# A change to a kernel

A Trainium2 kernel in Tile for eight cores. Each change is traced through the code before it is run; then its result is given, and at the end why.

## The reference

~~~python
import numpy as np
import jax
import jax.numpy as jnp
def _softmax(x, axis=-1):
    return jax.nn.softmax(x, axis=axis)
def _gelu(x):
    return jax.nn.gelu(x, approximate=True)
def _silu(x):
    return jax.nn.silu(x)
def _sigmoid(x):
    return jax.nn.sigmoid(x)
def _layernorm(x, axis=-1, eps=1e-05):
    m = jnp.mean(x, axis=axis, keepdims=True)
    v = jnp.var(x, axis=axis, keepdims=True)
    return (x - m) / jnp.sqrt(v + eps)
def _scatter_add(tgt, idx, src, axis=0):
    return tgt.at[idx].add(src)
def _segment_sum(src, seg, n):
    return jax.ops.segment_sum(src, seg, n)
kernel_name = 'mk_adj_resnorm_d2_adj_r2_051084'
def setup_float32(seed: int=0):
    np.random.seed(seed)
    _w = jnp.asarray
    def _rec_inputs():
        import jax
        import jax.numpy as jnp
        _gk = jax.random.key(0)
        x = 7.22e-05 + 1 * jax.random.normal(jax.random.fold_in(_gk, 1), (128, 128, 512), jnp.float32)
        _w = (1.0 + jnp.arange(128, dtype=jnp.float32)) ** (-0.5)
        _w = _w / _w.mean()
        _pij = jnp.clip(0.125 * _w[:, None] * _w[None, :], 0.0, 1.0)
        _a = jax.random.uniform(jax.random.fold_in(_gk, 2), (128, 128, 128)) < _pij
        _a = jnp.logical_or(_a, jnp.swapaxes(_a, -1, -2))
        _a = jnp.logical_or(_a, jnp.eye(128, dtype=bool))
        _af = _a.astype(jnp.float32)
        _af = _af * jax.random.uniform(jax.random.fold_in(_gk, 3), (128, 128, 128), jnp.float32, 0.05, 4.42607)
        adj = _af
        return (x, adj)
    x, adj = _rec_inputs()
    def _L0_gnn_setup():
        import jax, jax.numpy as jnp
        import numpy as np
        NUM_HEADS = 16
        key = jax.random.key(0)
        ks = jax.random.split(key, 7)
        B, N, D = (16, 256, 512)
        return {'x': jax.random.normal(ks[0], (B, N, D), dtype=jnp.float32), 'spatial_encoding': jax.random.normal(ks[1], (B, N, N), dtype=jnp.float32), 'edge_encoding': jax.random.normal(ks[2], (B, N, N), dtype=jnp.float32), 'Wq': jax.random.normal(ks[3], (D, D), dtype=jnp.float32) * D ** (-0.5), 'Wk': jax.random.normal(ks[4], (D, D), dtype=jnp.float32) * D ** (-0.5), 'Wv': jax.random.normal(ks[5], (D, D), dtype=jnp.float32) * D ** (-0.5), 'Wo': jax.random.normal(ks[6], (D, D), dtype=jnp.float32) * D ** (-0.5)}
    _L0_gnn_all = _L0_gnn_setup()
    _L0_gnn_in = {k: v for k, v in _L0_gnn_all.items() if k in ('Wq', 'Wk', 'Wv', 'Wo')}
    del _L0_gnn_all
    def _L1_gnn_setup():
        import jax, jax.numpy as jnp
        import numpy as np
        B, N, H, E = (64, 256, 512, 4)
        BN_EPS = 1e-05
        key = jax.random.key(0)
        ks = jax.random.split(key, 6)
        x = jax.random.normal(ks[0], (B, N, H), dtype=jnp.float32)
        adj = jax.random.uniform(ks[1], (B, N, N), dtype=jnp.float32)
        stdv = 1.0 / np.sqrt(H)
        expert_w = jax.random.uniform(ks[2], (E, H, H), minval=-stdv, maxval=stdv, dtype=jnp.float32)
        r_std = 1.0 / np.sqrt(H)
        router_w = jax.random.uniform(ks[3], (H, E), minval=-r_std, maxval=r_std, dtype=jnp.float32)
        router_b = jax.random.uniform(ks[4], (E,), minval=-r_std, maxval=r_std, dtype=jnp.float32)
        bn_gamma = jnp.ones((E, H), dtype=jnp.float32)
        bn_beta = jnp.zeros((E, H), dtype=jnp.float32)
        return {'x': x, 'adj': adj, 'router_w': router_w, 'router_b': router_b, 'expert_w': expert_w, 'bn_gamma': bn_gamma, 'bn_beta': bn_beta}
    _L1_gnn_all = _L1_gnn_setup()
    _L1_gnn_in = {k: v for k, v in _L1_gnn_all.items() if k in ('router_w', 'router_b', 'expert_w', 'bn_gamma', 'bn_beta')}
    del _L1_gnn_all
    return {'x': x, 'adj': adj, 'L0_gnn_Wq': _L0_gnn_in['Wq'], 'L0_gnn_Wk': _L0_gnn_in['Wk'], 'L0_gnn_Wv': _L0_gnn_in['Wv'], 'L0_gnn_Wo': _L0_gnn_in['Wo'], 'L1_gnn_router_w': _L1_gnn_in['router_w'], 'L1_gnn_router_b': _L1_gnn_in['router_b'], 'L1_gnn_expert_w': _L1_gnn_in['expert_w'], 'L1_gnn_bn_gamma': _L1_gnn_in['bn_gamma'], 'L1_gnn_bn_beta': _L1_gnn_in['bn_beta']}
def reference_float32(x, adj, L0_gnn_Wq, L0_gnn_Wk, L0_gnn_Wv, L0_gnn_Wo, L1_gnn_router_w, L1_gnn_router_b, L1_gnn_expert_w, L1_gnn_bn_gamma, L1_gnn_bn_beta):
    import jax
    import jax.numpy as jnp
    def _L0_gnn_ref(x, spatial_encoding, edge_encoding, Wq, Wk, Wv, Wo):
        import jax, jax.numpy as jnp
        import numpy as np
        NUM_HEADS = 16
        B, N, D = x.shape
        H = NUM_HEADS
        hd = D // H
        scale = D ** (-0.5)
        def split_heads(t):
            return t.reshape(B, N, H, hd).transpose(0, 2, 1, 3)
        q = split_heads(x @ Wq.T)
        k = split_heads(x @ Wk.T)
        v = split_heads(x @ Wv.T)
        bias = (spatial_encoding + edge_encoding)[:, None]
        a = jnp.einsum('bhnd,bhmd->bhnm', q, k) * scale + bias
        row_nonzero = jnp.any(a != 0, axis=-1, keepdims=True)
        a = jnp.where(row_nonzero, a, -jnp.inf)
        p = jax.nn.softmax(a, axis=-1)
        p = jnp.where(jnp.isnan(p), 0.0, p)
        o = jnp.einsum('bhnm,bhmd->bhnd', p, v)
        o = o.transpose(0, 2, 1, 3).reshape(B, N, D)
        return o @ Wo.T
    def _L1_gnn_ref(x, adj, router_w, router_b, expert_w, bn_gamma, bn_beta):
        import jax, jax.numpy as jnp
        import numpy as np
        B, N, H, E = (64, 256, 512, 4)
        BN_EPS = 1e-05
        scores = x.mean(axis=1) @ router_w + router_b
        top1 = jnp.argmax(scores, axis=-1)
        n_exp = expert_w.shape[0]
        W = expert_w[top1]
        support = jnp.einsum('bnh,bhk->bnk', x, W)
        out = jnp.einsum('bnm,bmk->bnk', adj, support)
        s = jax.ops.segment_sum(out.sum(axis=1), top1, num_segments=n_exp)
        ss = jax.ops.segment_sum((out * out).sum(axis=1), top1, num_segments=n_exp)
        cnt = jax.ops.segment_sum(jnp.ones_like(top1, dtype=out.dtype), top1, num_segments=n_exp) * out.shape[1]
        cnt = jnp.maximum(cnt, 1.0)[:, None]
        mean = s / cnt
        var = ss / cnt - mean * mean
        m = mean[top1][:, None, :]
        inv = jax.lax.rsqrt(var[top1][:, None, :] + BN_EPS)
        y = (out - m) * inv * bn_gamma[top1][:, None, :] + bn_beta[top1][:, None, :]
        return jax.nn.relu(y)
    x = _layernorm(x + _L0_gnn_ref(x, adj, adj, L0_gnn_Wq, L0_gnn_Wk, L0_gnn_Wv, L0_gnn_Wo), axis=-1)
    x = _layernorm(x + _L1_gnn_ref(x, adj, L1_gnn_router_w, L1_gnn_router_b, L1_gnn_expert_w, L1_gnn_bn_gamma, L1_gnn_bn_beta), axis=-1)
    return x
_drawn_inputs = setup_float32
def setup_float32(seed=0):
    import zlib
    import numpy as np
    out = dict(_drawn_inputs(seed))
    spreads = {'L1_gnn_bn_gamma': (1.0, 0.2), 'L1_gnn_bn_beta': (0.0, 0.1)}
    factors = {}
    for name, (base, spread) in spreads.items():
        noise = np.random.default_rng([zlib.crc32(name.encode()), seed]).standard_normal(out[name].shape)
        drawn = base * np.exp(spread * noise) if base else spread * noise
        out[name] = jnp.asarray(drawn.astype(out[name].dtype))
    for name, factor in factors.items():
        out[name] = (out[name] * factor).astype(out[name].dtype)
    return out
def setup_inputs():
    return {k: jnp.asarray(v).astype(jnp.bfloat16) for k, v in setup_float32(0).items()}
def reference(**inputs):
    out = reference_float32(**{k: v.astype(jnp.float32) for k, v in inputs.items()})
    return jax.tree.map(lambda v: v.astype(jnp.bfloat16), out)
~~~

## The kernel

This version passes the check below.

~~~python
from contextlib import nullcontext
from concourse import mybir
import concourse.bass as bass
from concourse.masks import make_identity
from concourse.libnrt import PhysicalAddress, logical_to_physical_core_id
from concourse.replica_groups import get_dma_mask_from_physical
F32 = mybir.dt.float32
BF = mybir.dt.bfloat16
I32 = mybir.dt.int32
ACT = mybir.ActivationFunctionType
OP = mybir.AluOpType
AX = mybir.AxisListType
NB = 16
G = 4
NH = 16
HD = 32
D = 512
N = 128
PIECES = (1,) * 16
SCALE = D ** -0.5
GROUPS = [list(range(8))]
def input_shard_spec():
    c = ("core_a", "core_b", "hbm")
    return {"x": (c, None, None), "adj": (c, None, None)}
def kernel(tc, ins, outs):
    nc = tc.nc
    x_d, adj_d, out_d = ins["x"], ins["adj"], outs[0]
    with tc.sbuf_pool(name="per", bufs=1) as per:
        x1 = [per.tile([128, D], BF, name=f"x1_{b}") for b in range(NB)]
        ob = [per.tile([128, D], BF, name=f"ob_{b}") for b in range(NB)]
        ident = per.tile([128, 128], BF, name="ident")
        make_identity(nc, ident[:])
        idx_i = per.tile([128, NB], I32, name="idx_i")
        stat_sb = per.tile([128, 37], F32, name="stat_sb")
        flag = per.tile([1, 1], I32, name="flag")
        gam = per.tile([128, 4, 4], BF, name="gam")
        bet = per.tile([128, 4, 4], BF, name="bet")
        gat = per.tile([128, 8, 37], F32, name="gat")
        eps = per.tile([128, 1], F32, name="eps")
        nc.gpsimd.memset(eps[:], 1e-5)
        nc.gpsimd.memset(stat_sb[:], 0.0)
        for safe in (False, True):
            if safe:
                rv = nc.values_load(flag[0:1, 0:1], min_val=0, max_val=1)
            with tc.If(rv != 0) if safe else nullcontext():
                phase1(tc, nc, ins, x1, ob, ident, idx_i, stat_sb, gam, bet, gat, safe)
                phase2(tc, nc, out_d, x1, ob, ident, idx_i, gam, bet, gat, eps, None if safe else flag)
def phase1(tc, nc, ins, x1, ob, ident, idx_i, stat_sb, gam, bet, gat, safe):
    x_d, adj_d = ins["x"], ins["adj"]
    with (
        tc.sbuf_pool(name="c1", bufs=1) as c1,
        tc.sbuf_pool(name="wk", bufs=2) as wk,
        tc.sbuf_pool(name="sm", bufs=4) as sm,
        tc.psum_pool(name="pw", bufs=7) as pw,
        tc.psum_pool(name="pst", bufs=1) as pst,
    ):
        xs = []
        adj = []
        wn = {}
        wT = {}
        for nm in ("Wq", "Wk", "Wv", "Wo"):
            wn[nm] = c1.tile([128, 4, D], BF, name=f"n{nm}")
            wT[nm] = c1.tile([128, 4, D], BF, name=f"t{nm}")
        ew = c1.tile([128, 4 * 4 * D], BF, name="ew")
        rw = c1.tile([128, 4, 4], BF, name="rw")
        rb = c1.tile([128, 4], BF, name="rb")
        io4 = c1.tile([128, G, 4], F32, name="io4")
        mhalf = c1.tile([128, 1], F32, name="mhalf")
        o128 = c1.tile([128, 1], BF, name="o128")
        ohall = c1.tile([128, NB, 4], BF, name="ohall")
        rbm = c1.tile([128, 4], BF, name="rbm")
        o1 = c1.tile([128, 128], BF, name="o1")
        vt = [c1.tile([128, NH, HD + 1], BF, name=f"v{i}") for i in range(4)]
        adj_all = c1.tile([128, NB, N], BF, name="adj_all")
        def load_x(g):
            t = c1.tile([128, G, D], BF, name=f"x_{g}")
            sl = slice(g * G, g * G + G)
            if g == 0:
                for i in range(G):
                    nc.sync.dma_start(out=t[:, i, :], in_=x_d[i])
            else:
                nc.sync.dma_start(out=t[:], in_=x_d[sl].rearrange("b n d -> n b d"))
            nc.sync.dma_start(out=adj_all[:, sl, :], in_=adj_d[sl].rearrange("b n m -> n b m"))
            for i in range(G):
                xs.append(t[:, i, :])
                adj.append(adj_all[:, g * G + i, :])
        def load_w(nm, eng):
            for c in range(4):
                eng.dma_start(out=wn[nm][:, c, :], in_=ins["L0_gnn_" + nm][c * 128:(c + 1) * 128, :])
        load_w("Wq", nc.scalar)
        load_x(0)
        load_w("Wk", nc.scalar)
        load_x(1)
        load_w("Wv", nc.scalar)
        load_w("Wo", nc.scalar)
        with nc.allow_non_contiguous_dma("small parameter loads"):
            nc.sync.dma_start(out=rw[:], in_=ins["L1_gnn_router_w"].rearrange("(c p) e -> p c e", p=128))
            nc.sync.dma_start(out=rb[:], in_=ins["L1_gnn_router_b"][:].partition_broadcast(128))
        load_x(2)
        load_x(3)
        for e in range(4):
            nc.sync.dma_start(out=ew[:, e * 2048:(e + 1) * 2048].rearrange("p (c k) -> p c k", c=4),
                              in_=ins["L1_gnn_expert_w"][e].rearrange("(c p) k -> p c k", p=128))
        with nc.allow_non_contiguous_dma("small parameter loads"):
            for e in range(4):
                nc.sync.dma_start(out=gam[:, e, :], in_=ins["L1_gnn_bn_gamma"][e].rearrange("(c p) -> p c", p=128))
                nc.sync.dma_start(out=bet[:, e, :], in_=ins["L1_gnn_bn_beta"][e].rearrange("(c p) -> p c", p=128))
        nc.gpsimd.memset(mhalf[:], -0.5)
        nc.gpsimd.memset(o128[:], 1.0 / 128)
        for v in vt:
            nc.gpsimd.memset(v[:, :, HD:HD + 1], 1.0)
        for g in range(G):
            for e in range(4):
                nc.gpsimd.memset(io4[:, g, e:e + 1], float(e - 4))
        nc.gpsimd.memset(o1[:], 1.0)
        nc.gpsimd.tensor_scalar(out=rbm[:], in0=rb[:], scalar1=1.0 / 128, scalar2=None, op0=OP.mult)
        def transpose_w(nm, oc):
            pt = pw.tile([128, 4, 128], BF, name="pt", tag="w")
            for ic in range(4):
                nc.tensor.transpose(pt[:, ic, :], wn[nm][:, oc, ic * 128:(ic + 1) * 128], ident[:])
            nc.vector.tensor_copy(wT[nm][:, :, oc * 128:(oc + 1) * 128], pt[:])
        st = pst.tile([128, 4, 2, 4], F32, name="st")
        aT = c1.tile([128, NB, N], BF, name="aT")
        rsall = c1.tile([128, NB, NH], F32, name="rsall")
        E = c1.tile([128, NB, N], BF, name="E")
        xaT, qT, kT, pt_, ot_, zT_ = {}, {}, {}, {}, {}, {}
        def xT(b):
            g, i = divmod(b, G)
            if i == 0:
                xaT[g] = wk.tile([128, 4, G * N], BF, name="xaT", bufs=3)
            pt = pw.tile([128, 4, N], BF, name="pt", tag="w")
            for c in range(4):
                nc.tensor.transpose(pt[:, c, :], xs[b][:, c * 128:(c + 1) * 128], ident[:])
            nc.vector.tensor_copy(xaT[g][:, :, i * N:(i + 1) * N], pt[:])
        def adjT(g):
            sl = slice(g * G, g * G + G)
            pt = pw.tile([128, G, N], BF, name="pt", tag="w")
            for i in range(G):
                nc.tensor.transpose(pt[:, i, :], adj[g * G + i], ident[:])
            nc.vector.tensor_copy(aT[:, sl, :], pt[:])
            nc.scalar.activation(E[:, sl, :], aT[:, sl, :], ACT.Exp, scale=2.0)
        def qk(g, c, which):
            dst, nm = ((qT, "Wq"), (kT, "Wk"))[which]
            if c == 0:
                dst[g] = wk.tile([128, 4, G * N], BF, name="qT" if which == 0 else "kT")
            pp = pw.tile([128, D], F32, name="pp", tag="w")
            for k in range(4):
                nc.tensor.matmul(pp[:], wT[nm][:, k, c * 128:(c + 1) * 128], xaT[g][:, k, :], start=(k == 0), stop=(k == 3))
            nc.scalar.copy(dst[g][:, c, :], pp[:])
        def vproj(b):
            g, i = divmod(b, G)
            v = vt[b % 4]
            pv = pw.tile([128, D], F32, name="pv", tag="w")
            for k in range(4):
                nc.tensor.matmul(pv[:], xaT[g][:, k, i * N:(i + 1) * N], wT["Wv"][:, k, :], start=(k == 0), stop=(k == 3))
            nc.scalar.copy(v[:, :, 0:HD], pv[:].rearrange("p (h d) -> p h d", h=NH))
        def scores(b):
            g, i = divmod(b, G)
            sl = slice(i * N, (i + 1) * N)
            s4 = [pw.tile([128, 4, N], F32, name=f"s{j}", tag="w") for j in range(4)]
            for c in range(4):
                for j in range(4):
                    pr = slice(32 * j, 32 * j + 32)
                    nc.tensor.matmul(s4[j][:, c, :], kT[g][pr, c, sl], qT[g][pr, c, sl], start=True, stop=True, skip_group_check=True)
            p = pt_[b] = wk.tile([128, NH, N], BF, name="p", bufs=3)
            for j in range(4):
                nc.scalar.activation(p[:, j * 4:j * 4 + 4, :], s4[j][:], ACT.Exp, scale=SCALE)
            for half in range(2):
                hs = slice(half * 8, half * 8 + 8)
                nc.vector.tensor_tensor(out=p[:, hs, :], in0=p[:, hs, :], in1=E[:, b, :].unsqueeze(1).to_broadcast([128, 8, N]), op=OP.mult)
        def pv(b):
            p, v = pt_[b], vt[b % 4]
            ot = ot_[b] = wk.tile([128, NH, HD], BF, name="ot")
            for hf in range(2):
                o = pw.tile([128, 8, HD + 1], F32, name="o", tag="w")
                for q in range(8):
                    h = hf * 8 + q
                    nc.tensor.matmul(o[:, q, :], p[:, (h % 4) * 4 + h // 4, :], v[:, h, :], start=True, stop=True, skip_group_check=True)
                rs = rsall[:, b, hf * 8:hf * 8 + 8].unsqueeze(2)
                nc.vector.reciprocal(rs, o[:, :, HD:HD + 1])
                nc.vector.tensor_tensor(out=ot[:, hf * 8:hf * 8 + 8, :], in0=o[:, :, 0:HD], in1=rs.to_broadcast([128, 8, HD]), op=OP.mult)
        def oTr(b):
            otf = ot_[b][:].rearrange("p h d -> p (h d)")
            po = pw.tile([128, 4, N], BF, name="po", tag="w")
            for c in range(4):
                nc.tensor.transpose(po[:, c, :], otf[:, c * 128:(c + 1) * 128], ident[:])
            oT = ot_[b] = wk.tile([128, 4, N], BF, name="oT")
            nc.vector.tensor_copy(oT[:], po[:])
        def wo_ln(b, act=False, pe_res=False):
            oT = ot_[b]
            pa = pw.tile([128, D], F32, name="pa", tag="w")
            if pe_res:
                nc.tensor.matmul(pa[:], ident[:], xs[b], start=True, stop=False)
            for c in range(4):
                nc.tensor.matmul(pa[:], oT[:, c, :], wT["Wo"][:, c, :], start=(c == 0 and not pe_res), stop=(c == 3))
            if pe_res:
                h_ = pa
            else:
                h_ = wk.tile([128, D], F32, name="h_")
                nc.vector.tensor_tensor(out=h_[:], in0=pa[:], in1=xs[b], op=OP.add)
            bs = sm.tile([128, 6], F32, name="bs")
            nc.vector.bn_stats(bs[:], h_[:])
            mv = sm.tile([128, 2], F32, name="mv")
            nc.vector.bn_aggr(mv[:], bs[:])
            ve = sm.tile([128, 1], F32, name="ve")
            nc.gpsimd.tensor_scalar(out=ve[:], in0=mv[:, 1:2], scalar1=1e-5, scalar2=None, op0=OP.add)
            rstd = sm.tile([128, 1], F32, name="rstd")
            nc.gpsimd.tensor_tensor(out=rstd[:], in0=ve[:], in1=mhalf[:], op=OP.pow)
            if act:
                nm = sm.tile([128, 1], F32, name="nm")
                nc.vector.tensor_scalar(out=nm[:], in0=mv[:, 0:1], scalar1=rstd[:], scalar2=-1.0, op0=OP.mult, op1=OP.mult)
                nc.scalar.activation(x1[b][:], h_[:], ACT.Identity, scale=rstd[:], bias=nm[:])
            else:
                nc.vector.tensor_scalar(out=x1[b][:], in0=h_[:], scalar1=mv[:, 0:1], scalar2=rstd[:], op0=OP.subtract, op1=OP.mult)
        def attn_safe(b):
            g, i = divmod(b, G)
            sl = slice(i * N, (i + 1) * N)
            v = vt[b % 4]
            ot = ot_[b] = wk.tile([128, NH, HD], BF, name="ot")
            a2 = wk.tile([128, N], F32, name="a2", bufs=1)
            nc.vector.tensor_scalar(out=a2[:], in0=adj[b], scalar1=2.0, scalar2=None, op0=OP.mult)
            for j in range(4):
                s4 = pw.tile([128, 4, N], F32, name="s4", tag="w")
                pr = slice(32 * j, 32 * j + 32)
                for c in range(4):
                    nc.tensor.matmul(s4[:, c, :], qT[g][pr, c, sl], kT[g][pr, c, sl], start=True, stop=True, skip_group_check=True)
                lg = wk.tile([128, 4, N], F32, name="lg", bufs=1)
                nc.vector.scalar_tensor_tensor(out=lg[:], in0=s4[:], scalar=SCALE, in1=a2[:].unsqueeze(1).to_broadcast([128, 4, N]),
                                               op0=OP.mult, op1=OP.add)
                mx = sm.tile([128, 4, 1], F32, name="mx_s")
                mn = sm.tile([128, 4, 1], F32, name="mn_s")
                nc.vector.tensor_reduce(out=mx[:], in_=lg[:], axis=AX.X, op=OP.max)
                nc.vector.tensor_reduce(out=mn[:], in_=lg[:], axis=AX.X, op=OP.min)
                nc.vector.tensor_tensor(out=lg[:], in0=lg[:], in1=mx[:].to_broadcast([128, 4, N]), op=OP.subtract)
                nc.vector.tensor_tensor(out=mx[:], in0=mx[:], in1=mn[:], op=OP.subtract)
                nz = sm.tile([128, 4, 1], F32, name="nz_s")
                nc.vector.tensor_scalar(out=nz[:], in0=mn[:], scalar1=0.0, scalar2=None, op0=OP.not_equal)
                nc.vector.tensor_scalar(out=mx[:], in0=mx[:], scalar1=0.0, scalar2=None, op0=OP.not_equal)
                nc.vector.tensor_tensor(out=nz[:], in0=nz[:], in1=mx[:], op=OP.max)
                pe_ = wk.tile([128, 4, N], BF, name="pe_", bufs=1)
                nc.scalar.activation(pe_[:], lg[:], ACT.Exp)
                sr = sm.tile([128, 4, 1], F32, name="sr_s")
                nc.vector.tensor_reduce(out=sr[:], in_=pe_[:], axis=AX.X, op=OP.add)
                nc.vector.reciprocal(sr[:], sr[:])
                nc.vector.tensor_tensor(out=sr[:], in0=sr[:], in1=nz[:], op=OP.mult)
                pT = pw.tile([128, 4, N], BF, name="pT", tag="w")
                for c in range(4):
                    nc.tensor.transpose(pT[:, c, :], pe_[:, c, :], ident[:])
                ps = wk.tile([128, 4, N], BF, name="ps", bufs=1)
                nc.vector.tensor_copy(ps[:], pT[:])
                o = pw.tile([128, 4, HD + 1], F32, name="o_s", tag="w")
                for c in range(4):
                    nc.tensor.matmul(o[:, c, :], ps[:, c, :], v[:, c * 4 + j, :], start=True, stop=True, skip_group_check=True)
                nc.vector.tensor_tensor(out=ot[:].rearrange("p (c j) d -> p j c d", j=4)[:, j], in0=o[:, :, 0:HD], in1=sr[:].to_broadcast([128, 4, HD]), op=OP.mult)
        def guard():
            bad = c1.tile([128, 2, NB * NH], F32, name="bad")
            rf = rsall[:].rearrange("p b h -> p (b h)")
            lo, hi = (1 - 1e-5) / 128, (1 + 1e-5) / 128
            nc.gpsimd.tensor_scalar(out=bad[:, 0, :], in0=rf, scalar1=2.0 ** -100, scalar2=2.0 ** 30, op0=OP.max, op1=OP.min)
            nc.gpsimd.tensor_scalar(out=bad[:, 1, :], in0=rf, scalar1=lo, scalar2=hi, op0=OP.max, op1=OP.min)
            nc.vector.tensor_tensor(out=bad[:, 0, :], in0=bad[:, 0, :], in1=rf, op=OP.not_equal)
            nc.vector.tensor_tensor(out=bad[:, 1, :], in0=bad[:, 1, :], in1=rf, op=OP.is_equal)
            b2 = sm.tile([128, 2], F32, name="b2")
            nc.vector.tensor_reduce(out=b2[:, 0:1], in_=bad[:], axis=AX.XY, op=OP.add)
            nc.vector.tensor_reduce(out=b2[:, 1:2], in_=amx[:], axis=AX.X, op=OP.max)
            nc.vector.tensor_scalar(out=b2[:, 1:2], in0=b2[:, 1:2], scalar1=13.5, scalar2=None, op0=OP.is_gt)
            nc.vector.tensor_tensor(out=b2[:, 0:1], in0=b2[:, 0:1], in1=b2[:, 1:2], op=OP.add)
            pf = pw.tile([1, 1], F32, name="pf", tag="w")
            nc.tensor.matmul(pf[:], b2[:, 0:1], o1f[:, 0:1], start=True, stop=True)
            nc.vector.tensor_copy(stat_sb[0:1, 36:37], pf[:])
        amx = c1.tile([128, NB // G], F32, name="amx")
        o1f = c1.tile([128, 128], F32, name="o1f")
        nc.gpsimd.memset(o1f[:], 1.0)
        def guard_E(g):
            nc.vector.tensor_reduce(out=amx[:, g:g + 1], in_=aT[:, g * G:g * G + G, :].rearrange("p b n -> p (b n)"),
                                    axis=AX.X, op=OP.max, apply_absolute_value=True)
        R = 2
        pr_, xh_ = {}, {}
        def rA(b0):
            pr = pr_[b0] = pw.tile([128, R, 8], F32, name="pr", tag="w")
            for i in range(R):
                for c in range(4):
                    nc.tensor.matmul(pr[:, i, c:c + 1], x1[b0 + i][:, c * 128:(c + 1) * 128], o128[:], start=True, stop=True, skip_group_check=True)
            pd = sm.tile([128, R, 4, 4], F32, name="pd")
            nc.vector.tensor_tensor(out=pd[:], in0=pr[:, :, 0:4].unsqueeze(2).to_broadcast([128, R, 4, 4]),
                                    in1=rw[:].rearrange("p c e -> p e c").unsqueeze(1).to_broadcast([128, R, 4, 4]), op=OP.mult)
            ps = xh_[b0] = sm.tile([128, R, 4], F32, name="ps")
            nc.vector.tensor_reduce(out=ps[:], in_=pd[:], axis=AX.X, op=OP.add)
        def rB(b0):
            pr = pr_[b0]
            nc.tensor.matmul(pr[:, :, 4:8], o1[:], rbm[:].unsqueeze(1).to_broadcast([128, R, 4]), start=True, stop=False, skip_group_check=True)
            nc.tensor.matmul(pr[:, :, 4:8], o1f[:], xh_[b0][:], start=False, stop=True, skip_group_check=True)
            sl = slice(b0, b0 + R)
            mx = sm.tile([128, R, 1], F32, name="mx")
            nc.vector.tensor_reduce(out=mx[:], in_=pr[:, :, 4:8], axis=AX.X, op=OP.max)
            eq = sm.tile([128, R, 4], F32, name="eq")
            nc.vector.tensor_tensor(out=eq[:], in0=pr[:, :, 4:8], in1=mx[:].to_broadcast([128, R, 4]), op=OP.is_ge)
            nc.vector.tensor_tensor(out=eq[:], in0=eq[:], in1=io4[:, 0:R, :], op=OP.mult)
            am = sm.tile([128, R, 1], F32, name="am")
            nc.vector.tensor_reduce(out=am[:], in_=eq[:], axis=AX.X, op=OP.min)
            nc.vector.tensor_scalar(out=idx_i[:, sl], in0=am[:].rearrange("p g o -> p (g o)"), scalar1=4.0, scalar2=3.0, op0=OP.add, op1=OP.min)
            nc.vector.tensor_tensor(out=ohall[:, sl, :], in0=io4[:, 0:R, :], in1=am[:].to_broadcast([128, R, 4]), op=OP.is_equal)
        def router(b0):
            rA(b0)
            rB(b0)
        def zt(b):
            pz = pw.tile([128, 4, N], F32, name="pz", tag="w")
            for c in range(4):
                nc.tensor.matmul(pz[:, c, :], x1[b][:, c * 128:(c + 1) * 128], aT[:, b, :], start=True, stop=True, skip_group_check=True)
            zT_[b] = wk.tile([128, 4, N], BF, name="zT", bufs=13)
            nc.scalar.copy(zT_[b][:], pz[:])
        def moe(b):
            ev = nc.tensor.value_load(idx_i[0:1, b:b + 1], min_val=0, max_val=3)
            pu = pw.tile([128, D], F32, name="pu", tag="w")
            for c in range(4):
                nc.tensor.matmul(pu[:], zT_[b][:, c, :], ew[:, bass.ds(ev * 2048 + c * 512, 512)], start=(c == 0), stop=(c == 3))
            sq = sq_[b] = wk.tile([128, D], BF, name="sq", bufs=7)
            if b < NB - 3:
                nc.scalar.copy(ob[b][:], pu[:])
                nc.scalar.activation(sq[:], ob[b][:], ACT.Square)
            else:
                nc.vector.tensor_copy(ob[b][:], pu[:])
                nc.scalar.activation(sq[:], pu[:], ACT.Square)
        sq_ = {}
        zero = c1.tile([128, 32], BF, name="zero")
        nc.gpsimd.memset(zero[:], 0.0)
        def stats(b):
            if b == 0:
                nc.tensor.matmul(st[:].rearrange("p c t e -> p (c t e)"), ident[:], zero[:], start=True, stop=False, skip_group_check=True)
            for q, src in enumerate((ob[b], sq_[b])):
                for c in range(4):
                    nc.tensor.matmul(st[:, c, q, :], src[:, c * 128:(c + 1) * 128], ohall[:, b, :], start=False, stop=(b == NB - 1),
                                     skip_group_check=True)
        def finish():
            nc.vector.tensor_reduce(out=stat_sb[:, 32:36], in_=ohall[:].rearrange("p b e -> p e b"), axis=AX.X, op=OP.add)
            nc.vector.tensor_copy(stat_sb[:, 0:32].rearrange("p (c t e) -> p c t e", c=4, t=2), st[:])
        def safe_order():
            for nm in ("Wq", "Wk", "Wv", "Wo"):
                for c in range(4):
                    transpose_w(nm, c)
            for g in range(NB // G):
                adjT(g)
                for i in range(G):
                    xT(g * G + i)
                for c in range(4):
                    qk(g, c, 0)
                    qk(g, c, 1)
                for b in range(g * G, g * G + G):
                    vproj(b)
                    attn_safe(b)
                    oTr(b)
                    wo_ln(b)
                    if b % R == R - 1:
                        router(b - R + 1)
                        for a in range(b - R + 1, b + 1):
                            zt(a)
                            moe(a)
                            stats(a)
        def warm(n):
            wz = c1.tile([128, D], BF, name="wz")
            nc.vector.memset(wz[:], 0.0)
            pd = pw.tile([128, D], F32, name="pd", tag="w")
            for _ in range(n):
                nc.tensor.matmul(pd[:], wz[:, 0:128], wz[:], start=True, stop=True, skip_group_check=True)
        def on(f, b, *a):
            if 0 <= b < NB:
                f(b, *a)
        def fast_order():
            warm(8)
            for c in range(4):
                xT(c)
                transpose_w("Wq", c)
            for c in range(4):
                qk(0, c, 0)
                transpose_w("Wk", c)
            for c in range(4):
                qk(0, c, 1)
                transpose_w("Wv", c)
            adjT(0)
            vproj(0)
            for c in range(4):
                transpose_w("Wo", c)
            for b in range(G, 2 * G):
                xT(b)
            LZ, LM = 3, 12
            for t in range(NB - 1):
                g, i = divmod(t, G)
                scores(t)
                if t < NB - G:
                    qk(g + 1, i, 0)
                else:
                    zt(t - LZ)
                    on(stats, t - LM - 1)
                on(wo_ln, t - 2, True)
                on(pv, t - 1)
                on(vproj, t + 1)
                on(xT, t + 2 * G)
                if t < NB - G:
                    qk(g + 1, i, 1)
                else:
                    moe(t - LM)
                if t >= LZ and (t - LZ) % R == R - 1:
                    rA(t - LZ - R + 1)
                if i == 2 and g < 3:
                    adjT(g + 1)
                if t < NB - G:
                    on(zt, t - LZ)
                on(oTr, t - 1)
                if t >= LZ and (t - LZ) % R == R - 1:
                    rB(t - LZ - R + 1)
                if i == 3 or t == 13:
                    guard_E(g)
            scores(15)
            zt(12)
            stats(2)
            wo_ln(13, True)
            pv(14)
            moe(3)
            moe(4)
            stats(3)
            oTr(14)
            pv(15)
            moe(5)
            stats(4)
            wo_ln(14, True, True)
            oTr(15)
            rA(12)
            zt(13)
            moe(6)
            wo_ln(15, True, True)
            rB(12)
            for b in range(7, 9):
                moe(b)
                stats(b - 2)
            zt(14)
            guard()
            for b in range(9, 11):
                moe(b)
                stats(b - 2)
            rA(14)
            zt(15)
            moe(11)
            stats(9)
            rB(14)
            for b in range(12, 16):
                moe(b)
                stats(b - 2)
            stats(14)
            stats(15)
        (safe_order if safe else fast_order)()
        with tc.collective(replica_groups=GROUPS, shared_outs=[gat[:]], sems=1, alternate_barrier_sems=safe) as cc:
            finish()
            inc = cc.remote_dma_broadcast_einops(gat[:], stat_sb[:], remote_sem=cc.sems[0], repeat="R p f -> S p R f")
            cc.wait_inc(cc.sems[0], inc, acquire=[gat[:]])
def phase2(tc, nc, out_d, x1, ob, ident, idx_i, gam, bet, gat, eps, flag):
    with (
        tc.sbuf_pool(name="c2", bufs=1) as c2,
        tc.sbuf_pool(name="land", bufs=1) as lp,
        tc.sbuf_pool(name="w2", bufs=3) as w2,
        tc.psum_pool(name="p2", bufs=1) as p2,
    ):
        land = [lp.tile([128, 7, w, D], BF, name=f"land{j}") for j, w in enumerate(PIECES)]
        evs = [None if b < 2 else nc.vector.value_load(idx_i[0:1, b:b + 1], min_val=0, max_val=3) for b in range(NB)]
        sums = c2.tile([128, 37], F32, name="sums")
        nc.vector.tensor_reduce(out=sums[:], in_=gat[:].rearrange("p r f -> p f r"), axis=AX.X, op=OP.add)
        rc = c2.tile([128, 4], F32, name="rc")
        nc.vector.tensor_scalar(out=rc[:], in0=sums[:, 32:36], scalar1=float(N), scalar2=1.0, op0=OP.mult, op1=OP.max)
        nc.vector.reciprocal(rc[:], rc[:])
        m_ = c2.tile([128, 4, 2, 4], F32, name="m_")
        nc.vector.tensor_tensor(out=m_[:].rearrange("p c t e -> p (c t) e"), in0=sums[:, 0:32].rearrange("p (q e) -> p q e", e=4), in1=rc[:].unsqueeze(1).to_broadcast([128, 8, 4]), op=OP.mult)
        var = c2.tile([128, 4, 4], F32, name="var")
        nc.vector.tensor_tensor(out=var[:], in0=m_[:, :, 0], in1=m_[:, :, 0], op=OP.mult)
        nc.vector.tensor_tensor(out=var[:], in0=m_[:, :, 1], in1=var[:], op=OP.subtract)
        sd = c2.tile([128, 4, 4], F32, name="sd")
        nc.scalar.activation(sd[:], var[:], ACT.Sqrt, bias=eps[:])
        nc.vector.reciprocal(sd[:], sd[:])
        A = c2.tile([128, 4, 4], BF, name="A")
        Bt = c2.tile([128, 4, 4], F32, name="Bt")
        Bb = c2.tile([128, 4, 4], BF, name="Bb")
        nc.vector.tensor_tensor(out=A[:], in0=sd[:], in1=gam[:].rearrange("p e c -> p c e"), op=OP.mult)
        nc.vector.tensor_tensor(out=Bt[:], in0=m_[:, :, 0], in1=A[:], op=OP.mult)
        nc.vector.tensor_tensor(out=Bb[:], in0=bet[:].rearrange("p e c -> p c e"), in1=Bt[:], op=OP.subtract)
        first = []
        for b in range(2):
            ev = nc.tensor.value_load(idx_i[0:1, b:b + 1], min_val=0, max_val=3)
            for src in (A, Bb):
                pt = p2.tile([128, D], F32, name="pt", tag="t", bufs=8)
                for c in range(4):
                    nc.tensor.matmul(pt[:, c * 128:(c + 1) * 128], src[:, c, bass.ds(ev, 1)].to_broadcast([128, 128]), ident[:],
                                     start=True, stop=True, skip_group_check=True)
                first.append(pt)
        if flag is not None:
            nc.vector.tensor_scalar(out=flag[:], in0=sums[0:1, 36:37], scalar1=0.0, scalar2=None, op0=OP.not_equal)
        res = [w2.tile([128, w, D], BF, name=f"res{j}", bufs=1) for j, w in enumerate(PIECES)]
        slot = [(j, i) for j, w in enumerate(PIECES) for i in range(w)]
        def finish_batch(b):
            t = w2.tile([128, D], BF, name="t") if b >= 2 else w2.tile([128, D], BF, name="t0", bufs=1)
            nc.vector.tensor_tensor(out=t[:], in0=ob[b][:], in1=tabs[0][:, bass.ds(evs[b] * D, D)] if b >= 2 else first[2 * b][:], op=OP.mult)
            nc.vector.tensor_tensor(out=t[:], in0=t[:], in1=tabs[1][:, bass.ds(evs[b] * D, D)] if b >= 2 else first[2 * b + 1][:], op=OP.add)
            r = w2.tile([128, D], BF, name="r")
            if b < 2:
                nc.vector.scalar_tensor_tensor(out=r[:], in0=t[:], scalar=0.0, in1=x1[b][:], op0=OP.max, op1=OP.add)
            else:
                y = w2.tile([128, D], BF, name="y")
                nc.scalar.activation(y[:], t[:], ACT.Relu)
                nc.vector.tensor_tensor(out=r[:], in0=y[:], in1=x1[b][:], op=OP.add)
            bs = w2.tile([128, 6], F32, name="bs")
            nc.vector.bn_stats(bs[:], r[:])
            mv = w2.tile([128, 2], F32, name="mv")
            nc.vector.bn_aggr(mv[:], bs[:])
            s2 = w2.tile([128, 1], F32, name="s2")
            nc.scalar.activation(s2[:], mv[:, 1:2], ACT.Sqrt, bias=eps[:])
            nc.vector.reciprocal(s2[:], s2[:])
            j, i = slot[b]
            nc.vector.tensor_scalar(out=res[j][:, i, :], in0=r[:], scalar1=mv[:, 0:1], scalar2=s2[:], op0=OP.subtract, op1=OP.mult)
        tabs = []
        finish_batch(0)
        for q, src in enumerate((A, Bb)):
            tab = c2.tile([128, 4 * D], BF, name=f"tab{q}")
            for e in range(4):
                pt = p2.tile([128, D], F32, name="pt", tag="t", bufs=8)
                for c in range(4):
                    nc.tensor.matmul(pt[:, c * 128:(c + 1) * 128], src[:, c, e:e + 1].to_broadcast([128, 128]), ident[:],
                                     start=True, stop=True, skip_group_check=True)
                nc.scalar.copy(tab[:, e * D:(e + 1) * D], pt[:])
            tabs.append(tab)
        for b in range(1, NB):
            finish_batch(b)
        n_p = len(PIECES)
        with tc.collective(replica_groups=GROUPS, shared_outs=[l[:] for l in land], sems=n_p) as cc:
            for arm in tc.SwitchCoreId([mybir.EngineType.Pool, mybir.EngineType.SP], n=256):
                rank = arm.logical % 8
                base = arm.logical - rank
                if rank == 0:
                    cc.wait_entry_barrier(synchronizes=[l[:] for l in land])
                    b0 = 0
                    for j, w in enumerate(PIECES):
                        tot = 0
                        for r_ in range(1, 8):
                            sp = logical_to_physical_core_id(base + r_, arm.node_id_4)
                            tot += bin(get_dma_mask_from_physical(sp, arm.pa.phys)).count("1")
                        cc.wait_inc(cc.sems[j], tot, acquire=[land[j][:]])
                        nc.sync.dma_start(out=out_d[b0:b0 + w].rearrange("b n d -> n b d"), in_=res[j][:])
                        assert w == 1
                        nc.sync.dma_start(out=out_d[:].rearrange("(r b) n d -> n r b d", b=NB)[:, 1:8, b0, :], in_=land[j][:, :, 0, :])
                        b0 += w
                else:
                    t_ = PhysicalAddress.from_phys(logical_to_physical_core_id(base, arm.node_id_4), arm.node_id_4)
                    mask = get_dma_mask_from_physical(arm.pa.phys, t_.phys)
                    for j in range(n_p):
                        cc.remote_dma(land[j][:, rank - 1], res[j][:], remote_sem=cc.sems[j], pid=t_.pnc,
                                      routing_id=t_.rid, dma_engine_mask=mask)
~~~

## The check

Each version is built for the chip and then run in the instruction-level simulator with its race detector on. The run must end, and the outputs must be finite and agree with the reference within bounds. A version can fail by a data race, a semaphore race, a deadlock, NaN or inf, wrong values, a read of memory that it has not written, or a refusal by the build. The simulator fills memory that was never written with NaN and refuses most reads of bytes that still belong to an earlier tile. Tile gives a tile its slot at its first write; tiles of one tag take their slots in the order in which the code first writes them, while other ready work may be reordered; a deadlock over slots is found when the kernel is built. The race detector takes semaphore waits and drains, with what follows from them, as order. Queue order serves between TensorE's matmuls and transposes, except in the row-tile case below; on another engine it does not order a compute instruction's write after an earlier compute instruction's read, whatever the distance. It also counts as data races, when nothing orders them, two engines on one PSUM bank and 32-partition quadrant, reads included; two matmuls from different row tiles of one tiling mode into one bank and quadrant; and two Pool instructions in which different Q7 cores both read or both write the same 16 partitions, the cores being counted from each operand's start partition. A wait on an engine's compute instruction covers its earlier compute instructions. Most reads of SBUF or PSUM bytes last written under another tensor's name are refused, padding included.

## Change 1, to the kernel above

~~~diff
--- before.py
+++ after.py
@@ -51,8 +51,7 @@
         tc.sbuf_pool(name="c1", bufs=1) as c1,
         tc.sbuf_pool(name="wk", bufs=2) as wk,
         tc.sbuf_pool(name="sm", bufs=4) as sm,
-        tc.psum_pool(name="pw", bufs=7) as pw,
-        tc.psum_pool(name="pst", bufs=1) as pst,
+        tc.psum_pool(name="pw", bufs=8) as pw,
     ):
         xs = []
         adj = []
@@ -119,7 +118,6 @@
             for ic in range(4):
                 nc.tensor.transpose(pt[:, ic, :], wn[nm][:, oc, ic * 128:(ic + 1) * 128], ident[:])
             nc.vector.tensor_copy(wT[nm][:, :, oc * 128:(oc + 1) * 128], pt[:])
-        st = pst.tile([128, 4, 2, 4], F32, name="st")
         aT = c1.tile([128, NB, N], BF, name="aT")
         rsall = c1.tile([128, NB, NH], F32, name="rsall")
         E = c1.tile([128, NB, N], BF, name="E")
@@ -170,7 +168,7 @@
                 nc.vector.tensor_tensor(out=p[:, hs, :], in0=p[:, hs, :], in1=E[:, b, :].unsqueeze(1).to_broadcast([128, 8, N]), op=OP.mult)
         def pv(b):
             p, v = pt_[b], vt[b % 4]
-            ot = ot_[b] = wk.tile([128, NH, HD], BF, name="ot")
+            ot = ot_[b] = wk.tile([128, NH, HD], BF, name="ot", bufs=3)
             for hf in range(2):
                 o = pw.tile([128, 8, HD + 1], F32, name="o", tag="w")
                 for q in range(8):
@@ -216,7 +214,7 @@
             g, i = divmod(b, G)
             sl = slice(i * N, (i + 1) * N)
             v = vt[b % 4]
-            ot = ot_[b] = wk.tile([128, NH, HD], BF, name="ot")
+            ot = ot_[b] = wk.tile([128, NH, HD], BF, name="ot", bufs=3)
             a2 = wk.tile([128, N], F32, name="a2", bufs=1)
             nc.vector.tensor_scalar(out=a2[:], in0=adj[b], scalar1=2.0, scalar2=None, op0=OP.mult)
             for j in range(4):
@@ -275,9 +273,9 @@
             nc.vector.tensor_reduce(out=amx[:, g:g + 1], in_=aT[:, g * G:g * G + G, :].rearrange("p b n -> p (b n)"),
                                     axis=AX.X, op=OP.max, apply_absolute_value=True)
         R = 2
-        pr_, xh_ = {}, {}
+        xh_ = {}
         def rA(b0):
-            pr = pr_[b0] = pw.tile([128, R, 8], F32, name="pr", tag="w")
+            pr = pw.tile([128, R, 4], F32, name="pr", tag="w")
             for i in range(R):
                 for c in range(4):
                     nc.tensor.matmul(pr[:, i, c:c + 1], x1[b0 + i][:, c * 128:(c + 1) * 128], o128[:], start=True, stop=True, skip_group_check=True)
@@ -287,14 +285,14 @@
             ps = xh_[b0] = sm.tile([128, R, 4], F32, name="ps")
             nc.vector.tensor_reduce(out=ps[:], in_=pd[:], axis=AX.X, op=OP.add)
         def rB(b0):
-            pr = pr_[b0]
-            nc.tensor.matmul(pr[:, :, 4:8], o1[:], rbm[:].unsqueeze(1).to_broadcast([128, R, 4]), start=True, stop=False, skip_group_check=True)
-            nc.tensor.matmul(pr[:, :, 4:8], o1f[:], xh_[b0][:], start=False, stop=True, skip_group_check=True)
+            pr = pw.tile([128, R, 4], F32, name="ps_", tag="w")
+            nc.tensor.matmul(pr[:], o1[:], rbm[:].unsqueeze(1).to_broadcast([128, R, 4]), start=True, stop=False, skip_group_check=True)
+            nc.tensor.matmul(pr[:], o1f[:], xh_[b0][:], start=False, stop=True, skip_group_check=True)
             sl = slice(b0, b0 + R)
             mx = sm.tile([128, R, 1], F32, name="mx")
-            nc.vector.tensor_reduce(out=mx[:], in_=pr[:, :, 4:8], axis=AX.X, op=OP.max)
+            nc.vector.tensor_reduce(out=mx[:], in_=pr[:], axis=AX.X, op=OP.max)
             eq = sm.tile([128, R, 4], F32, name="eq")
-            nc.vector.tensor_tensor(out=eq[:], in0=pr[:, :, 4:8], in1=mx[:].to_broadcast([128, R, 4]), op=OP.is_ge)
+            nc.vector.tensor_tensor(out=eq[:], in0=pr[:], in1=mx[:].to_broadcast([128, R, 4]), op=OP.is_ge)
             nc.vector.tensor_tensor(out=eq[:], in0=eq[:], in1=io4[:, 0:R, :], op=OP.mult)
             am = sm.tile([128, R, 1], F32, name="am")
             nc.vector.tensor_reduce(out=am[:], in_=eq[:], axis=AX.X, op=OP.min)
@@ -322,18 +320,19 @@
                 nc.vector.tensor_copy(ob[b][:], pu[:])
                 nc.scalar.activation(sq[:], pu[:], ACT.Square)
         sq_ = {}
-        zero = c1.tile([128, 32], BF, name="zero")
-        nc.gpsimd.memset(zero[:], 0.0)
         def stats(b):
+            st = pw.tile([128, 4, 2, 4], F32, name="st", tag="w")
+            for q, src in enumerate((ob[b], sq_[b])):
+                for c in range(4):
+                    nc.tensor.matmul(st[:, c, q, :], src[:, c * 128:(c + 1) * 128], ohall[:, b, :], start=True, stop=True, skip_group_check=True)
+            acc = stat_sb[:, 0:32]
+            sf = st[:].rearrange("p c t e -> p (c t e)")
             if b == 0:
-                nc.tensor.matmul(st[:].rearrange("p c t e -> p (c t e)"), ident[:], zero[:], start=True, stop=False, skip_group_check=True)
-            for q, src in enumerate((ob[b], sq_[b])):
-                for c in range(4):
-                    nc.tensor.matmul(st[:, c, q, :], src[:, c * 128:(c + 1) * 128], ohall[:, b, :], start=False, stop=(b == NB - 1),
-                                     skip_group_check=True)
+                nc.vector.tensor_copy(acc, sf)
+            else:
+                nc.vector.tensor_tensor(out=acc, in0=acc, in1=sf, op=OP.add)
         def finish():
             nc.vector.tensor_reduce(out=stat_sb[:, 32:36], in_=ohall[:].rearrange("p b e -> p e b"), axis=AX.X, op=OP.add)
-            nc.vector.tensor_copy(stat_sb[:, 0:32].rearrange("p (c t e) -> p c t e", c=4, t=2), st[:])
         def safe_order():
             for nm in ("Wq", "Wk", "Wv", "Wo"):
                 for c in range(4):
@@ -390,43 +389,45 @@
                     qk(g + 1, i, 0)
                 else:
                     zt(t - LZ)
-                    on(stats, t - LM - 1)
-                on(wo_ln, t - 2, True)
+                on(oTr, t - 2)
                 on(pv, t - 1)
                 on(vproj, t + 1)
                 on(xT, t + 2 * G)
+                on(wo_ln, t - 2, True)
                 if t < NB - G:
                     qk(g + 1, i, 1)
                 else:
                     moe(t - LM)
+                    on(stats, t - LM - 1)
                 if t >= LZ and (t - LZ) % R == R - 1:
                     rA(t - LZ - R + 1)
                 if i == 2 and g < 3:
                     adjT(g + 1)
                 if t < NB - G:
                     on(zt, t - LZ)
-                on(oTr, t - 1)
                 if t >= LZ and (t - LZ) % R == R - 1:
                     rB(t - LZ - R + 1)
                 if i == 3 or t == 13:
                     guard_E(g)
             scores(15)
             zt(12)
+            oTr(13)
+            pv(14)
+            moe(3)
             stats(2)
             wo_ln(13, True)
-            pv(14)
-            moe(3)
+            oTr(14)
             moe(4)
+            pv(15)
             stats(3)
-            oTr(14)
-            pv(15)
+            wo_ln(14, True, True)
             moe(5)
-            stats(4)
-            wo_ln(14, True, True)
             oTr(15)
             rA(12)
             zt(13)
             moe(6)
+            stats(4)
+            stats(5)
             wo_ln(15, True, True)
             rB(12)
             for b in range(7, 9):
~~~

### Trace

1. The diff, in order.
- Pools: `pw` goes from 7 to 8 slots; pool `pst` and the persistent `st` go.
- `ot` (tag in `wk`) goes from 2 to 3 slots in `pv` and `attn_safe`.
- `rA`/`rB`: `pr_` goes; `pr` becomes [128,2,4] in `rA`, and `rB` takes its own tile `ps_`, tag `w`.
- `stats`: each call takes its own `st` in tag `w` and starts fresh; VectorE copies (b == 0) or adds it into `stat_sb[:, 0:32]`. `zero` goes, as does the copy in `finish`.
- `fast_order`: `oTr(t-2)`, `wo_ln(t-2)` and `stats` move in the loop; the tail is reordered around `stats(2)` to `stats(5)`.

2. PSUM space. Every `w` tile pads to one bank of 2 KiB; `s4`, at 4*128*4 = 2048 bytes, fills one exactly. Eight slots make 8 banks, the whole of PSUM. Before it was 7 + 1. `p2` also uses 8, after phase 1's pools close. Space closes. SBUF grows by one `ot` slot of 16*32*2 = 1024 bytes less the 64 bytes of `zero`: small.

3. Can eight shared slots deadlock? `scores` first-writes four tiles, released by four Exp activations that need no later `w` tile. `rA`'s `pr` was held from `rA` to `rB`; now its last reader is the `pd` multiply, right after its matmuls. `rB`'s tile is freed by `tensor_reduce` and `is_ge`. `st` is freed by its copy or add. `wo_ln(14, True, True)` holds `pa` until the Identity activation, whose other inputs come from VectorE and Pool only. No tile waits on one that is written later. Closed.

4. Attention order at a middle trip, t = 5: `scores(5)`, `oTr(3)`, `pv(4)`, `wo_ln(3)`. `ot_[3]` was set by `pv(3)` at t = 4; `oTr(3)` reads it and replaces it with `oT`, which `wo_ln(3)` takes. At t = 1, `oTr(-1)` is skipped by `on` and `pv(0)` runs; at t = 2, `oTr(0)` finds `ot_[0]`. At t = 14: `oTr(12)`, `pv(13)`, `wo_ln(12)`. Tail: `oTr(13)`, `pv(14)`, `wo_ln(13)`, `oTr(14)`, `pv(15)`, `wo_ln(14)`, `oTr(15)`, `wo_ln(15)`. Each batch goes pv, oTr, wo_ln. `vt[b % 4]`: `vproj(t+1)` at t = 5 writes `vt[2]`, last read by `pv(2)` at t = 3. Closed.

5. Does the router read `x1` before its write? `rA(0)` runs at t = 4; `wo_ln(1)` was at t = 3. `rA(10)` at t = 14 needs `x1[11]`, from `wo_ln(11)` at t = 13. `rA(12)` in the tail follows `wo_ln(13)`, and `zt(13)` too. `rA(14)` follows `wo_ln(15)`. Closed.

6. `rB`'s new tile: the first matmul, bf16 `o1` by `rbm`, has `start=True` over all 8 columns; the second, fp32 `o1f` by `xh_`, adds. By the Trainium skill's page on PSUM, `first_mm` clears the bits of the bank and later matmuls add where they are set. The group is not interrupted in its own bank. VectorE's reads cover only those 8 columns, all written. In `rA`, `pr[:, :, 0:4]` is likewise all written. Closed.

7. New `st`: eight N=4 matmuls per call, each with `start=True`, on disjoint 4-column ranges: 4*2*4 = 32 columns, all written. Clearing bits leaves earlier data in place, and nothing accumulates afterwards, so each product stays. All use K = 128, so there are no separate row tiles. VectorE reads one PSUM operand, `sf`, and one SBUF operand, `acc`, both starting at partition 0: legal. The in-place add has identical input and output addresses, in fp32.

8. Who writes `acc` first? `memset(stat_sb)` on Pool, then the `b == 0` copy. In the loop, t = 12 gives `moe(0)` and skips `stats(-1)`; t = 13 gives `moe(1)`, `stats(0)`; t = 14 gives `moe(2)`, `stats(1)`. The copy therefore precedes all adds. `finish` writes only columns 32:36 and `guard` column 36. The broadcast reads `stat_sb` after `finish`, with the dependencies tracked by tile. Closed. In the safe pass the b == 0 copy starts over, so old sums do not remain.

9. Is each batch's `stats` called exactly once? With a running sum this decides the statistics. Tail after t = 14: `moe(3)`, `stats(2)`; `moe(4)`, `stats(3)`; `moe(5)`, `moe(6)`, then the new lines `stats(4)` and `stats(5)`. Then comes `for b in range(7, 9):`, the hunk's last context line, whose body is unchanged: `moe(b)`, `stats(b - 2)`. At b = 7 that is `stats(5)` again; at b = 8, `stats(6)`. Then `range(9, 11)` gives 7 and 8, `moe(11)` goes with `stats(9)`, `range(12, 16)` gives 10 to 13, then 14 and 15. Batch 5 is counted twice; all others once.

10. Does the second call fail otherwise? `sq_[5]` lies in a ring of 7; its slot is next taken by `sq` of batch 12, whose write comes after both calls. `ob[5]` persists. The read is legal, so the values are finite and the add simply happens twice.

11. Size of the error. `finish` counts from `ohall`, so `cnt` holds batch 5 once, while sum and sum of squares hold it twice. Every core does this, so 8 of 128 batches are extra: on average `ss/cnt` rises by about 1/16 and the standard deviation by about 3%. An expert with few batches that gets several of the eight is off by more. The mean also takes in an extra share of batch 5's column means. Every output passes through `A` and `Bb`, so y shifts by some 3% of its size, plus an offset; the final layernorm after adding `x1` removes only part. That leaves roughly 1 to 2% rms, well above bf16 rounding, but not gross. The bounds are not printed.

12. Could the guard send it to the correct safe pass? `flag` depends on `rsall` and `amx` alone, not on `stats`. With adj at most about 4.4, `amx` stays under 13.5, so this check does not trip. The safe order, which calls `stats` once per batch, is not expected to run.

13. Weighing. Orders, slots, banks and operands closed. One fault is certain on every schedule: `stats(5)` added in the tail and again by the loop at b = 7, giving wrong batch-norm mean and variance. The only doubt is whether the bounds are loose enough to let a few percent of scale pass. The forecast is finite outputs that miss the reference.

Verdict before the run: it gives wrong values (chance of passing: 27 in 100).

### Result

The version gave wrong values.

~~~text
AssertionError: relative error 2.043377e-02 > 2e-2
assert 0.020433767506244937 < 0.02
~~~

## Trying a fix

Step 9 found this fault: `stats(5)` stands in the tail and runs again from `stats(b - 2)` at b = 7. Its doubled sums over a single count give the message's relative error, 2.043377e-02, just above the bound 2e-2. The added call has to go.

~~~diff
--- before.py
+++ after.py
@@ -428,5 +428,4 @@
             moe(6)
             stats(4)
-            stats(5)
             wo_ln(15, True, True)
             rB(12)
~~~

Batches 0 to 15 now each enter `stat_sb[:, 0:32]` once, in rising order, matching the count from `ohall`. No tile or space is added; one `st` fewer is taken, and the `sq` ring of 7 still has batch 5 read at b = 7, before batch 12. The failing run reached the comparison without a race. What remains is whether some other error shares the small excess; the order and operands give no sign of it. Chance of passing: 93 in 100.

The patched version passed the check.

The run confirms that deleting the extra `stats(5)` brings the outputs within the bounds; the patched version was not run on a chip. It cures the fault, since the sums and the count now cover the same batches, and it adds no order. It gives up one line of the change's tail and nothing else of it. Each other batch already entered once, so no other call needs mending.

## Why change 1 failed

The rule comes from the code and the reference: the sums and the count must cover the same batches. Before the change, `fast_order` called `stats(5)` only from the loop at b = 7, and that alone protected these lines: a second call would have been added in PSUM too. A chip would be harmed as well, because the code itself adds twice; the size of the error there was not measured.

The trace in hindsight. The forecast was right. Step 9 decided it by listing every `stats` call. Step 10 holds as well: the second read is legal, so the fault could show only in the values.

Step 11 was an estimate, "roughly 1 to 2% rms", with unseen bounds; the measured error lies just above its upper end, in a measure that is not printed, and is so close to the limit that the doubt about the bounds was reasonable. Its 3% for y is an average over experts: an expert that receives no core's batch 5 keeps its right statistics. Step 12 tested `amx` but not the `rsall` terms; the wrong output fits its guess that the safe pass did not repair the result. The patched version passes with only the repeated call removed, which confirms that this call alone put the error over the bound.

To carry over. When a change moves calls that add to a running sum and a loop beside them keeps its bounds, list every index each call and loop trip produces, and check that each occurs once and matches the separate count.
